# A change to a kernel

A Trainium2 kernel in raw Bass. Each change is traced through the code before it is run; then its result is given, and at the end why.

## The inputs

From the reference program:

~~~python
kernel_name = 'mk_seq_preln_d4_jaxref_r8_fb8ea1'
~~~

The reference program's inputs, by name, type and shape:

~~~text
L0_attn_x: float32 [4, 1024, 128]
L0_attn_W_Q: float32 [128, 128]
L0_attn_W_K: float32 [128, 128]
L0_attn_W_V: float32 [128, 128]
L0_attn_W_O: float32 [128, 128]
L0_ffn_w_gate: float32 [128, 8]
L0_ffn_w_expert: float32 [128, 128]
L0_ffn_b_expert: float32 [128]
L1_attn_qkv_w: float32 [3072, 128]
L1_attn_z_w: float32 [1024, 128]
L1_attn_b_w: float32 [8, 128]
L1_attn_a_w: float32 [8, 128]
L1_attn_conv_w: float32 [3072, 1, 4]
L1_attn_dt_bias: float32 [8]
L1_attn_A_log: float32 [8]
L1_attn_norm_w: float32 [128]
L1_attn_out_w: float32 [128, 1024]
L1_ffn_Wqkv: float32 [6, 128, 3072]
L1_ffn_q_scale: float32 [6, 64]
L1_ffn_k_scale: float32 [6, 64]
L1_ffn_Wo: float32 [6, 1024, 128]
L1_ffn_ln_g: float32 [6, 128]
L1_ffn_ln_b: float32 [6, 128]
L1_ffn_W1: float32 [6, 128, 682]
L1_ffn_b1: float32 [6, 682]
L1_ffn_W2: float32 [6, 341, 128]
L1_ffn_b2: float32 [6, 128]
L2_ffn_gate_w: float32 [8, 128]
L2_ffn_w1: float32 [8, 256, 128]
L2_ffn_w2: float32 [8, 128, 256]
L2_ffn_w3: float32 [8, 256, 128]
L3_attn_Wq: float32 [128, 128]
L3_attn_Wk: float32 [128, 128]
L3_attn_Wv: float32 [128, 128]
L3_attn_Wb: float32 [128, 4]
L3_attn_conv_q_w: float32 [128, 4]
L3_attn_conv_k_w: float32 [128, 4]
L3_attn_conv_v_w: float32 [128, 4]
L3_attn_local_w: float32 [128, 7]
L3_attn_mid_w: float32 [128, 25]
L3_attn_r_w1: float32 [184, 368]
L3_attn_r_b1: float32 [368]
L3_attn_r_w2: float32 [368, 16]
L3_attn_r_b2: float32 [16]
L3_attn_mix_w: float32 [4, 32]
L3_attn_onorm_w: float32 [32]
L3_attn_Wo: float32 [128, 128]
L3_ffn_router_w: float32 [8, 128]
L3_ffn_router_b: float32 [8]
L3_ffn_expert_w: float32 [8, 128, 128]
L3_ffn_expert_b: float32 [8, 128]
~~~

## The kernel

This version passes the check below. Parts that the changes do not touch are left out, as marked.

~~~python
import math
from contextlib import ExitStack
import numpy as np
import concourse.bass as bass
from concourse import mybir
F32 = mybir.dt.float32
U32 = mybir.dt.uint32
ACT = mybir.ActivationFunctionType
ALU = mybir.AluOpType
AX = mybir.AxisListType
ds = bass.ds
P = 128
BATCH = 4
BLOCKS = 8
TILES = BATCH * BLOCKS
SEQ = BLOCKS * P
G = 4
LN_EPS = 1e-5
NEG = -1e30
class Stage:
# ... lines 21 to 27 left out
    def sb(self, name, shape, dt=F32):
        return self.ctx.enter_context(self.nc.sbuf_tensor(f"{self.name}_{name}", shape, dt))
    def ps(self, name, shape=(P, 512)):
        return self.ctx.enter_context(self.nc.psum_tensor(f"{self.name}_{name}", list(shape), F32))
    def sems(self, names):
        made = {n: self.ctx.enter_context(self.nc.semaphore(f"{self.name}_{n}")) for n in names.split()}
        nums = sorted(sem.num for sem in made.values())
        starts = [n for n in nums if n - 1 not in nums]
        ends = [n + 1 for n in nums if n + 1 not in nums]
        self.ranges = [range(a, b) for a, b in zip(starts, ends)]
        return made
# ... lines 39 to 50 left out
        self.engine, self.sem, self.n = engine, sem, 0
# ... lines 52 to 57 left out
def flat(ap):
    return ap.rearrange("p a d -> p (a d)")
# ... lines 60 to 63 left out
        s = st.sems("loaded")
# ... lines 65 to 160 left out
HG = 4
# ... lines 162 to 267 left out
def causal_heads(nc, st, X, XNT, c, WT, WOT, Qtok, Ktok, Vaug, pv):
# ... lines 269 to 273 left out
    part = st.sb("part", [P, 2, 4, HG])
# ... lines 275 to 289 left out
    with nc.Block(no_gpsimd_drain=True) as block:
# ... lines 291 to 430 left out
        def _(a):
# ... lines 432 to 439 left out
            def keep(key, to):
                a.wait_ge(s["slot_full"], plan.slot[key] + 1)
                a.activation(to, slot_of(key).rearrange("p k n -> p (k n)"), ACT.Copy).then_inc(s["slot_a"], 1)
# ... lines 443 to 455 left out
            def take_sums(n, k):
                a.wait_ge(s["weighed"], n * ROUNDS0 + CHUNK_END[k] + 1)
                a.activation(sums[:, k, :], pv[:], ACT.Copy).then_inc(s["sums_out"], 1)
            def keep_ring(key, to):
                a.wait_ge(s["ring_full"], plan.ring[key] + 1)
                a.activation(to, ring_of(key), ACT.Copy).then_inc(s["ring_a"], 1)
# ... lines 462 to 501 left out
        def _(v):
# ... lines 503 to 532 left out
            def normalize(n, k):
# ... lines 534 to 540 left out
                v.tensor_tensor(O[:, n // NGRP % 2, 4 * k:4 * k + 4, g * HG * HD0:(g + 1) * HG * HD0]
                                .rearrange("p t (h d) -> p t h d", d=HD0), o[:, :, :, 0:HD0],
                                rsum[:].unsqueeze(3).broadcast_to([P, 4, HG, HD0]), ALU.mult).then_inc(s["ring_v"], 1)
# ... lines 544 to 571 left out
def l0_ffn_stage(nc, X, XNT, c, w_gate, w_expert, b_expert):
    BANKS = 4
    with Stage(nc, "f0") as st:
# ... lines 575 to 580 left out
        at = st.sb("at", [P, TILES, 8], U32)
# ... lines 582 to 587 left out
        s = st.sems("loaded logits_ready y_ready chosen shifted exps place_ready y_used chain")
        with nc.Block(no_gpsimd_drain=True) as block:
# ... lines 590 to 600 left out
            def _(pe):
# ... lines 602 to 605 left out
                def experts(g):
# ... lines 607 to 612 left out
                    last.then_inc(s["y_ready"], 1)
# ... lines 614 to 617 left out
                pe.matmul(flat(place[:]), c.upto, flat(choice[:]), start=True, stop=True).then_inc(s["place_ready"], 1)
# ... lines 619 to 621 left out
            def _(v):
# ... lines 623 to 653 left out
                for g in range(TILES // G):
                    v.wait_ge(s["y_ready"], g + 1)
# ... lines 656 to 663 left out
TAPS = 4
RMS_EPS = 1e-6
LEVELS = [1, 2, 4, 8, 16, 32, 64]
def l1_gates_stage(nc, XNT, c, a_b_wT, rows, g_all, beta_all):
    H = HEADS1
    with Stage(nc, "g1") as st:
# ... lines 670 to 673 left out
        s = st.sems("rows_ps ab_ps row_kept rate_ready lin_ready th_ready mag_ready soft_ready done chain act_chain")
        full = [P, TILES, H]
        with nc.Block(no_gpsimd_drain=True) as block:
            @block.tensor
            def _(pe):
                pe.matmul(flat(pr[:]), c.ones[0:1, :], rows, start=True, stop=True).then_inc(s["rows_ps"], 1)
# ... lines 680 to 683 left out
            def _(a):
# ... lines 685 to 688 left out
                a.activation(th[:], ab[:, :, H:], ACT.Tanh, scale=0.5).then_inc(s["th_ready"], 1)
# ... lines 690 to 693 left out
            def _(v):
# ... lines 695 to 707 left out
                step(v.tensor_scalar(beta_all[:], th[:], 0.5, 0.5, ALU.mult, ALU.add))
                v.wait_ge(s["soft_ready"], 1)
                step(v.tensor_tensor(relu[:], relu[:], mag[:], ALU.add))
                v.tensor_tensor(g_all[:], relu[:], bc[:, :, H:].broadcast_to(full), ALU.mult).then_inc(s["done"], 1)
                v.wait_ge(s["done"], 1)
        st.end_step()
def l1_attention_stage(nc, X, XNT, c, d):
    H = HEADS1
    xnt4 = XNT[:].rearrange("p (b s) -> p b s", b=BATCH)
    with Stage(nc, "a1") as outer:
        abT = outer.sb("abT", [P, 2 * H])
        load_turned(nc, "a1t", [(abT[:, 0:H], d["L1_attn_a_w"]), (abT[:, H:2 * H], d["L1_attn_b_w"])], c)
        g_all = outer.sb("g_all", [P, TILES, H])
        beta_all = outer.sb("beta_all", [P, TILES, H])
        rows = outer.sb("rows", [1, 2 * H])
        half_norm = outer.sb("half_norm", [P, 2])
        small = outer.sb("small", [P, SMALL + 1, 32])
        with Stage(nc, "a1c") as st:
            s = st.sems("loaded done")
            with nc.Block(no_gpsimd_drain=True) as block:
                @block.sync
                def _(sp):
                    sp.dma_start(rows[:, 0:H], d["L1_attn_dt_bias"].rearrange("(a d) -> a d", a=1)).then_inc(s["loaded"], 16)
                    sp.dma_start(rows[:, H:2 * H], d["L1_attn_A_log"].rearrange("(a d) -> a d", a=1)).then_inc(s["loaded"], 16)
                    sp.dma_start(half_norm[:, 0:1], d["L1_attn_norm_w"].rearrange("(d a) -> d a", a=1)).then_inc(s["loaded"], 16)
# ... lines 733 to 735 left out
                def _(v):
                    v.wait_ge(s["loaded"], 64)
                    v.tensor_scalar(half_norm[:, 1:2], half_norm[:, 0:1], 0.5, None, ALU.mult).then_inc(s["done"], 1)
# ... lines 739 to 753 stand in the diff
            s = st.sems("zeroed sums_ps decays_ready")
            sums = st.ps("sums", (P, 3, 4 * P))
            with nc.Block(no_gpsimd_drain=True) as block:
                @block.tensor
                def _(pe):
                    for n, m in enumerate((c.upto, c.after, c.ones)):
                        last = pe.matmul(sums[:, n, 0:TILES * H], m, flat(g_all[:]), start=True, stop=True)
# ... lines 761 to 768 left out
                def _(v):
                    v.memset(XT[:], 0.0)
                    v.memset(T64[:], 0.0)
                    v.memset(S[:], 0.0)
                    v.memset(hist[:, :, :, 0:TAPS - 1], 0.0)
                    v.tensor_scalar(nb_all[:], beta_all[:], -1.0, None, ALU.mult)
                    v.memset(eps[:], RMS_EPS).then_inc(s["zeroed"], 1)
# ... lines 776 to 791 stand in the diff
    N, Nc, lev = st.sb("N", four), st.sb("Nc", tiny), st.sb("lev", [P, SMALL, G, 32])
    T, XTc, Zt, Zt6 = st.sb("T", tiny), st.sb("XTc", tiny), st.sb("Zt", tiny), st.sb("Zt6", [P, G, 64])
# ... lines 794 to 806 stand in the diff
    def of_chunk(x, t):
# ... lines 808 to 813 stand in the diff
        return tuple(step - n if 0 <= step - n < CHUNKS else None for n in range(4))
    steps = CHUNKS + 3
    with nc.Block(no_gpsimd_drain=True) as block:
        @block.sync
        def _(sp):
            for n in range(HEADS1):
                if n >= 1:
                    sp.wait_ge(s["w_ps"], 2 * n)
                if n >= 2:
                    sp.wait_ge(s["conv_ready"], 2 * BLOCKS * (n - 1))
                for k in range(3):
                    at = (k * HEADS1 + n) * P
                    sp.dma_start(raw_w[:, k, :], d["L1_attn_qkv_w"][at:at + P, :]).then_inc(s["loaded"], 16)
                    sp.dma_start(taps[:, n % 2, k, :], d["L1_attn_conv_w"][at:at + P, :, :].rearrange("p a t -> p (a t)")
                                 ).then_inc(s["loaded"], 16)
                sp.dma_start(raw_w[:, 3, :], d["L1_attn_z_w"][n * P:(n + 1) * P, :]).then_inc(s["loaded"], 16)
                sp.dma_start(raw_w[:, 4, :], d["L1_attn_out_w"][:, n * P:(n + 1) * P]).then_inc(s["loaded"], 16)
        @block.tensor
        def _(pe):
            def turn_weights(n, part):
                if n is None:
                    return
                if part == 0:
                    pe.wait_ge(s["loaded"], 8 * 16 * (n + 1))
                    if n >= 1:
# ... lines 839 to 848 stand in the diff
                for b in range(G):
                    last = pe.matmul(out[:, b, :], lhs(b), rhs(b), start=True, stop=True)
                last.then_inc(sem, 1)
            def turn_four(out, src, sem):
                for b in range(G):
                    last = pe.transpose(out[:, b, :], src[:, b, :], c.ident)
                last.then_inc(sem, 1)
# ... lines 856 to 863 left out
            for step in range(steps):
# ... lines 865 to 889 left out
                def tx(n):
# ... lines 891 to 894 left out
                    if n < SMALL:
# ... lines 896 to 899 left out
                        if n == 1 and step % BLOCKS in (6, 7) and step // BLOCKS + 1 < HEADS1:
                            pe.wait_ge(s["w_ready"], 2 * (step // BLOCKS + 1) + step % BLOCKS - 5)
                        if n == 1 and e is not None:
                            pe.wait_ge(s["added"], e + 1)
                        blocks_of(bank[4], Zt, lambda p, b: XTc[p, b, :], s["x_ps"])
                    elif n == 5:
                        pe.wait_ge(s["x4_ready"], q + 1)
                        hi = quarter(1)
                        for b in range(G):
                            last = pe.matmul(bank[2][hi, b, 0:32], XT[hi, v, b, hi], Zt[hi, b, :], start=True, stop=True)
                        last.then_inc(s["t_ps"], 1)
                        for b in range(G):
                            for lo, hi in BLOCK_PAIRS:
                                last = pe.matmul(bank[4][quarter(lo), b, 0:32], Zt[quarter(hi), b, :],
                                                 XT[quarter(hi), v, b, quarter(hi)], start=True, stop=True)
                        last.then_inc(s["x_ps"], 1)
                    else:
                        pe.wait_ge(s["x5_ready"], q + 1)
                        for b in range(G):
# ... lines 919 to 942 stand in the diff
                        pe.wait_ge(s["s_used"], r)
                    pe.wait_ge(s["gatez_ready"], r + 1)
                    four_of(bank[5], lambda b: conv[:, r % 3, K, b, :], lambda b: S[:, b, :], s["kS_ps"])
                if e is not None:
                    pe.wait_ge(s["y_ready"], e + 1)
                    pe.wait_ge(s["E_ready"], min(step, CHUNKS))
                    turn_four(bank[7], y, s["yT_ps"])
                if r is not None:
                    pe.wait_ge(s["conv_ready"], 2 * r + 2)
                    four_of(bank[6], lambda b: conv[:, r % 3, QC, b, :], lambda b: S[:, b, :], s["qS_ps"])
# ... lines 953 to 966 stand in the diff
                    if q is not None or r is not None:
                        pe.wait_ge(s["x6_ready"], r + 1)
                    four_of(bank[4], lambda b: yT[:, b, :], lambda b: weights(e)[:, OUT_W, :], s["out_ps"])
                if r is not None:
                    pe.wait_ge(s["R_ready"], r + 1)
                    pe.wait_ge(s["x6_ready"], r + 1)
                    if r >= 1:
                        pe.wait_ge(s["yT_ready"], r)
                    pe.wait_ge(s["E_ready"], min(step, CHUNKS))
                    four_of(bank[7], lambda b: XT[:, r % 2, b, :], lambda b: R[:, b, :], s["u_ps"])
                zt(1)
# ... lines 978 to 984 stand in the diff
                    pe.wait_ge(s["u_ready"], r + 1)
                    pe.wait_ge(s["AT_ready"], r + 1)
                    four_of(bank[5], lambda b: AT[:, r % 2, b, :], lambda b: u[:, b, :], s["o_ps"])
# ... lines 988 to 991 left out
                if r is not None and r % BLOCKS < BLOCKS - 1:
                    four_of(bank[6], lambda b: ktok[:, r % 2, b, :], lambda b: uend[:, b, :], s["s_ps"])
                tx(2)
                if j is not None:
# ... lines 996 to 1020 stand in the diff
                turn_weights(next_head(step, 5), 0)
                turn_weights(next_head(step, 6), 1)
        @block.scalar
        def _(a):
            def keep_weights(n, part):
                if n is None:
                    return
# ... lines 1028 to 1039 stand in the diff
                        a.wait_ge(s["out_ps"], BLOCKS * (n - 1))
# ... lines 1041 to 1047 stand in the diff
                j, q, r, e = phases(step)
                def evict_z(n):
                    if q is None:
# ... lines 1051 to 1054 left out
                    if n < 6:
                        a.activation(Zt[:], bank[1][:, :, 0:32], ACT.Copy).then_inc(s["zt_ready"], 1)
                    else:
                        a.activation(Zt6[64:P], bank[1][64:P, :, 0:64], ACT.Copy).then_inc(s["zt_ready"], 1)
# ... lines 1059 to 1065 stand in the diff
                if q is not None:
                    a.wait_ge(s["N_ready"], q + 1)
                    if q >= 1:
                        a.wait_ge(s["lev_ready"], q)
                    for n in range(4):
                        last = a.activation(Nc[quarter(n)], N[quarter(n), :, quarter(n)], ACT.Copy)
                    last.then_inc(s["Nc_ready"], 1)
                if e is not None:
                    a.wait_ge(s["yT_ps"], e + 1)
                    if e >= 1:
                        a.wait_ge(s["out_ps"], e)
                    a.activation(yT[:], bank[7][:], ACT.Copy).then_inc(s["yT_ready"], 1)
                if q is not None:
                    a.wait_ge(s["ktok_ps"], q + 1)
                    a.activation(ktok[:, q % 2], bank[3][:], ACT.Copy).then_inc(s["ktok_ready"], 1)
                keep_raw(0, 0)
                evict_z(1)
                keep_raw(1, 3)
                evict_z(2)
                if r is not None:
                    a.wait_ge(s["o_done"], r + 1)
                    for b in range(G):
                        last = a.activation(osq[:, b, :], o[:, b, :], ACT.Square, accum_out=msq[:, b:b + 1])
                    last.then_inc(s["msq_ready"], 1)
                evict_z(3)
                if r is not None:
# ... lines 1092 to 1097 stand in the diff
                        a.wait_ge(s["strict_ready"], j)
                        a.wait_ge(s["incl_ready"], j)
                    a.activation(E[:], bank[7][:], ACT.Exp).then_inc(s["E_ready"], 1)
                if q is not None:
                    a.wait_ge(s["vtok_ps"], q + 1)
                    a.activation(vtok[:, q % 2], bank[3][:], ACT.Copy).then_inc(s["vtok_ready"], 1)
                if q is not None:
# ... lines 1105 to 1107 left out
                    a.activation(T64[quarter(0), :, 0:32], T[quarter(0)], ACT.Copy)
                    a.activation(T64[quarter(1), :, 32:64], T[quarter(1)], ACT.Copy).then_inc(s["T64a_ready"], 1)
                evict_z(5)
                if q is not None:
                    a.wait_ge(s["t_ps"], q + 1)
                    a.activation(T64[quarter(1), :, 0:32], bank[2][quarter(1), :, 0:32], ACT.Copy).then_inc(s["T64b_ready"], 1)
                    a.wait_ge(s["z_ps"], q + 1)
                    a.activation(gatez[:, q % 2], bank[5][:], ACT.Tanh, scale=0.5).then_inc(s["tanh_ready"], 1)
                evict_z(6)
                keep_weights(next_head(step, 5), 0)
                keep_weights(next_head(step, 6), 1)
        @block.gpsimd
# ... lines 1120 to 1135 stand in the diff
                    g.tensor_tensor(newS[:], S[:], spread(of_chunk(decays[:, 2], r), P), ALU.mult).then_inc(s["newS_ready"], 1)
                if j is not None:
                    if j >= 1:
                        g.wait_ge(s["strict_ready"], j)
                    g.tensor_tensor(sb[:], c.strict.unsqueeze(1).broadcast_to(four),
                                    spread(of_chunk(nb_all[:], j), P), ALU.mult).then_inc(s["sb_ready"], 1)
                if q is not None:
# ... lines 1143 to 1146 left out
                    g.tensor_tensor(lev[:], Nc[:].unsqueeze(1).broadcast_to([P, SMALL, G, 32]),
                                    small[:, 0:SMALL, :].unsqueeze(2).broadcast_to([P, SMALL, G, 32]),
                                    ALU.mult).then_inc(s["lev_ready"], 1)
                    g.wait_ge(s["X_ready"], LD * (q + 1))
                    g.tensor_tensor(XT[:, q % 2].rearrange("p b (k x) -> p b k x", x=32),
                                    XTc[:].unsqueeze(2).broadcast_to([P, G, 4, 32]),
                                    c.head_blocks.rearrange("p (k x) -> p k x", x=32).unsqueeze(1).broadcast_to([P, G, 4, 32]),
                                    ALU.mult).then_inc(s["x4_ready"], 1)
                if j is not None:
                    g.wait_ge(s["E_ready"], j + 1)
                    g.wait_ge(s["sb_ready"], j + 1)
                    if j >= 1:
                        g.wait_ge(s["N_ready"], j)
                    g.tensor_tensor(Estrict[:], E[:], sb[:], ALU.mult).then_inc(s["strict_ready"], 1)
                    if j >= 1:
                        g.wait_ge(s["AT_ready"], j)
# ... lines 1163 to 1168 stand in the diff
                            g.memset(hist[:, :, :, 0:T0], 0.0).then_inc(s["hist_kept"], 1)
        @block.vector
        def _(v):
            chain = Chain(v, s["chain"])
            ident = small[:, SMALL:SMALL + 1, :].broadcast_to(tiny)
            for step in range(steps):
                j, q, r, e = phases(step)
                slot = None if q is None else q % 2
# ... lines 1177 to 1189 stand in the diff
                                                      in1=into, op0=ALU.mult, op1=ALU.add)
# ... lines 1191 to 1197 stand in the diff
                    v.wait_ge(s["X_ready"], LD * q + n)
                    v.wait_ge(s["x_ps"], LX * q + n)
                    v.tensor_tensor(XTc[:], bank[4][:, :, 0:32], XTc[:], ALU.add).then_inc(s["X_ready"], 1)
                    v.wait_ge(s["X_ready"], LD * q + n + 1)
                    v.transpose(flat(T[:]), flat(XTc[:])).then_inc(s["T_ready"], 1)
# ... lines 1203 to 1206 left out
                if r is not None:
                    v.wait_ge(s["kS_ps"], r + 1)
                    chain(v.tensor_tensor(kS[:], bank[5][:], decay[0], ALU.mult))
                    v.wait_ge(s["vtok_ready"], r + 1)
                    v.tensor_tensor(R[:], vtok[:, r % 2], kS[:], ALU.subtract).then_inc(s["R_ready"], 1)
# ... lines 1212 to 1218 stand in the diff
                    v.wait_ge(s["lev_ready"], q + 1)
                    if q >= 1:
# ... lines 1221 to 1226 left out
                    v.transpose(flat(T[:]), flat(XTc[:])).then_inc(s["T_ready"], 1)
                if e is not None:
                    v.wait_ge(s["out_ps"], e + 1)
                    v.wait_ge(s["rstd_ready"], e + 1)
# ... lines 1231 to 1234 left out
                    last.then_inc(s["added"], 1)
                if r is not None:
# ... lines 1237 to 1241 left out
                    if r >= 1:
                        v.wait_ge(s["msq_ready"], r)
                    v.tensor_tensor(o[:], bank[6][:], decay[0], ALU.mult).then_inc(s["qS_used"], 1)
                grow(1)
                convolve(0, 0, 1)
                if r is not None:
                    v.wait_ge(s["o_ps"], r + 1)
                    v.wait_ge(s["qS_used"], r + 1)
                    v.tensor_tensor(o[:], bank[5][:], o[:], ALU.add).then_inc(s["o_done"], 1)
                    if r % BLOCKS < BLOCKS - 1:
                        v.wait_ge(s["s_ps"], r + 1 - r // BLOCKS)
                        v.wait_ge(s["newS_ready"], r + 1)
                        v.tensor_tensor(S[:], bank[6][:], newS[:], ALU.add).then_inc(s["s_used"], 1)
                    else:
                        v.wait_ge(s["newS_ready"], r + 1)
                        v.memset(S[:], 0.0).then_inc(s["s_used"], 1)
                grow(2)
                convolve(0, 1, T0)
                if r is not None:
                    v.wait_ge(s["o_done"], r + 1)
                    v.tensor_tensor(y[:], o[:], gatez[:, r % 2], ALU.mult).then_inc(s["y_ready"], 1)
                grow(3)
# ... lines 1264 to 1269 stand in the diff
                        last = v.tensor_copy(XT[quarter(lo), slot, :, quarter(hi)], bank[4][quarter(lo), :, 0:32])
                    last.then_inc(s["x5_ready"], 1)
# ... lines 1272 to 1274 left out
                if q is not None:
                    v.wait_ge(s["tanh_ready"], q + 1)
                    v.scalar_tensor_tensor(out=gatez[:, slot], in0=gatez[:, slot], scalar=1.0, in1=bank[5][:],
# ... lines 1278 to 1283 stand in the diff
            v.wait_ge(s["added"], CHUNKS)
    st.end_step()
DEPTH = 6
HEADSW = 16
HDW = 64
INNER = HEADSW * HDW
WINDOW = 32
# ... lines 1291 to 1299 left out
def scale_rotation(g, scaled, rope, qks):
    for n in range(2):
        last = g.tensor_tensor(scaled[:, 2 * n], rope[:, 2 * n], qks[:, n:n + 1, :].broadcast_to([P, BLOCKS + 1, HDW]), ALU.mult)
        for k in range(2):
            o, p = k * 32, 32 - k * 32
            last = g.tensor_tensor(scaled[:, 2 * n + 1, :, o:o + 32], rope[:, 2 * n + 1, :, o:o + 32],
                                   qks[:, n:n + 1, p:p + 32].broadcast_to([P, BLOCKS + 1, 32]), ALU.mult)
    return last
def l1_ffn_stage(nc, X, padded, XNT, c, d):
    Y = padded[:, 1:TILES + 1, :]
    with Stage(nc, "w") as outer:
        rope = outer.sb("rope", [P, 4, BLOCKS + 1, HDW])
        scaled = outer.sb("scaled", [P, 4, BLOCKS + 1, HDW])
# ... lines 1313 to 1321 left out
        with Stage(nc, "wc") as st:
            s = st.sems("loaded")
# ... lines 1324 to 1355 left out
        with Stage(nc, "wl") as st:
            s = st.sems("loaded scaled_ready")
            with nc.Block(no_gpsimd_drain=True) as block:
# ... lines 1359 to 1365 left out
                def _(g):
                    g.wait_ge(s["loaded"], 16 * len(attention_loads(0)))
                    scale_rotation(g, scaled, rope, qks).then_inc(s["scaled_ready"], 1)
# ... lines 1369 to 1379 left out
        with Stage(nc, "wx") as st:
            s = st.sems("added")
            with nc.Block(no_gpsimd_drain=True) as block:
                @block.vector
                def _(v):
                    v.tensor_tensor(X[:], X[:], Y, ALU.add).then_inc(s["added"], 1)
                    v.wait_ge(s["added"], 1)
            st.end_step()
def window_attention_steps(nc, st, Y, XNT, c, scaled, band, has_prev, wqkv, wo, loads):
    H, A, W = HEADSW, HEADSW // 2, P // WINDOW
# ... lines 1390 to 1395 left out
    rot, part = (XNT[:, n * 2 * INNER:(n + 1) * 2 * INNER].rearrange("p (n h d) -> p n h d", n=2, d=HDW)
# ... lines 1397 to 1412 left out
    s = st.sems("xT_ps xT_ready q_ps k_ps v_ps v_ready v_moved sq_q sq_k k_norm_in q_norm_in k_clamped q_clamped k_log q_log k_rnorm q_rnorm "
# ... lines 1414 to 1417 left out
    bank = {Q: 0, K: 2}
# ... lines 1419 to 1434 left out
    def x_of(n):
        return xT[:, n // BLOCKS % 2, n % BLOCKS * P:(n % BLOCKS + 1) * P]
    def pipeline_step(block, k, fetch=None, turn_in=None, project=None, score=None, attend=None):
        u, w = k % 2, (k + 1) % 2
        def now(engine, name, each=1):
            engine.wait_ge(s[name], each * count(name, k))
        def before(engine, name, each=1):
# ... lines 1442 to 1459 left out
        def _(g):
# ... lines 1461 to 1466 left out
            if project is not None:
                for n, (part_in, summed, rnorm_in, done) in enumerate((("k_part", "k_sum", "k_rnorm", "k_rot"),
# ... lines 1469 to 1471 left out
                    g.tensor_tensor(rot[:, at], rot[:, at], part[:, at], ALU.add).then_inc(s[summed], 1)
# ... lines 1473 to 1485 left out
        def _(a):
# ... lines 1487 to 1490 left out
            def inverse_root(n, ready, used, logged, done):
                now(a, ready)
                a.activation(log[:, n, :], norm[:, n, :], ACT.Ln, scale=LOG_SCALE).then_inc(s[logged], 1)
                now(a, logged)
                before(a, used)
                a.activation(rnorm[:, n, :], log[:, n, :], ACT.Exp, scale=-0.5, bias=unscale[:]).then_inc(s[done], 1)
            if attend is not None:
# ... lines 1498 to 1500 left out
                a.activation(flat(pc[:]), flat(sc[:]), ACT.Exp, scale=QK_SCALE).then_inc(s["probs_ready"], 1)
# ... lines 1502 to 1507 left out
            if attend is not None:
                now(a, "pT_ps")
                before(a, "o_ps")
                a.activation(flat(pT[:]), two_banks(back, 0), ACT.Copy).then_inc(s["pT_ready"], 1)
            if project is not None:
# ... lines 1513 to 1515 left out
                a.activation(v_all[:, w, :], two_banks(front, bank[K]), ACT.Copy).then_inc(s["v_ready"], 1)
                now(a, "kT_ps")
                a.activation(kT[:, w, :, WINDOW:KEYS],
                             front[:, bank[K]:bank[K] + 2, :].rearrange("p k (h n) -> p (k h) n", n=P),
                             ACT.Copy).then_inc(s["kT_ready"], 1)
            if attend is not None:
                now(a, "oT_ps")
                a.activation(flat(oT[:]), two_banks(back, 0), ACT.Copy).then_inc(s["oT_ready"], 1)
            if fetch is not None:
# ... lines 1525 to 1527 left out
                a.activation(xT[HALFW:P, buf, at + 1:at + 1 + P], front[HALFW:P, bank[Q], 0:P],
                             ACT.Copy).then_inc(s["xT_ready"], 1)
            if project is not None:
                now(a, "qT_ps")
                a.activation(qT[:, w], front[:, bank[Q]:bank[Q] + 2, :].rearrange("p k (h n) -> p (k h) n", n=P),
                             ACT.Copy).then_inc(s["qT_ready"], 1)
        @block.tensor
        def _(pe):
# ... lines 1536 to 1613 left out
            if attend is not None:
# ... lines 1615 to 1617 left out
                last.then_inc(s["out_ps"], 1)
        @block.vector
        def _(v):
# ... lines 1621 to 1642 left out
            def add_out(n):
                mine = Y[:, ds(n + 1, 1), :].rearrange("p a d -> p (a d)")
                v.wait_ge(s["out_ps"], n + 1)
                v.tensor_tensor(mine, back[:, 0, 0:P], mine, ALU.add).then_inc(s["added"], 1)
# ... lines 1647 to 1676 left out
            if attend == TILES - 1:
                add_out(attend)
                v.wait_ge(s["added"], TILES)
# ... lines 1680 to 1713 left out
def geglu_steps(nc, st, Y, c, shifts, w1, w2, b1, gb, loads, scaled, rope, qks):
# ... lines 1715 to 1724 left out
    s = st.sems("ones_set shifted stats_done aggr_done var_ready std_ready rstd_done xn_ready xn_ps xnT_ready a_ps g_ps "
# ... lines 1726 to 1866 left out
                v.tensor_tensor(Y[:, tiles_of(i), :], outp[:, i % 2], Y[:, tiles_of(i), :], ALU.add).then_inc(s["added"], 1)
# ... lines 1868 to 1883 left out
def l2_attention_stage(nc, X, XN, XNT, c):
    with Stage(nc, "a2") as st:
# ... lines 1886 to 1891 left out
        scale = st.sb("scale", [P, 2, SEQ])
# ... lines 1893 to 2037 left out
def l2_ffn_stage(nc, X, XNT, c, gate_w, w1, w2, w3):
    with Stage(nc, "f2") as outer:
# ... lines 2040 to 2050 left out
        with Stage(nc, "f2s") as st:
            full = [P, TILES, EXPERTS]
            NG = TILES // G
            lg, size, gap, first, second, rest = (st.sb(n, full) for n in ("lg", "size", "gap", "first", "second", "rest"))
# ... lines 2055 to 2057 left out
            at = st.sb("at", [P, TILES, 8], U32)
# ... lines 2059 to 2069 left out
            with nc.Block(no_gpsimd_drain=True) as block:
# ... lines 2071 to 2081 left out
                def _(pe):
# ... lines 2083 to 2095 left out
                    for i, (g, e) in enumerate(work):
                        xs = XNT[:, g * G * P:(g + 1) * G * P]
# ... lines 2098 to 2179 left out
PATHS = 4
# ... lines 2181 to 2195 left out
def l3_paths_stage(nc, outer, XN, XNT, c, d, outs):
    proj = outer.sb("proj", [P, 3, P])
    wb = outer.sb("wb", [P, HEADS3])
    taps = outer.sb("taps", [P, 3, TAPS])
# ... lines 2200 to 2224 left out
                v.tensor_scalar(taps[:], taps[:], 0.5, None, ALU.mult).then_inc(s["scaled"], 1)
# ... lines 2226 to 2237 left out
def l3_paths_steps(nc, st, XNT, c, b, proj, wb, taps, wide_taps, raw, act, qk, vh, lm, bp, nbp, rnq, k_tok, outs):
# ... lines 2239 to 2249 left out
    with nc.Block(no_gpsimd_drain=True) as block:
# ... lines 2251 to 2327 left out
        def _(v):
# ... lines 2329 to 2331 left out
            def convolve(out, src, w, taps_n, between={}):
                step(v.tensor_scalar(out, src[:, taps_n - 1:taps_n - 1 + SEQ], w[:, taps_n - 1:taps_n], None, ALU.mult))
                for i in range(taps_n - 1):
                    if i in between:
                        between[i]()
                    last = v.scalar_tensor_tensor(out=out, in0=src[:, i:i + SEQ], scalar=w[:, i:i + 1], in1=out,
                                                  op0=ALU.mult, op1=ALU.add)
                    if i < taps_n - 2:
                        step(last)
                return last
# ... lines 2342 to 2371 left out
def l3_chunk_steps(nc, st, c, small, within, qk, bp, nbp, rnq, k_tok, outs):
    H = HEADS3
# ... lines 2374 to 2376 left out
    sb, N, T, Zt = (st.sb(n, tiny) for n in ("sb", "N", "T", "Zt"))
    lev = st.sb("lev", [P, SMALL] + tiny[1:])
    AT, XT = (st.sb(n, [P, 2] + tiny[1:]) for n in ("AT", "XT"))
    S, R, u = (st.sb(n, [P, BATCH, 32]) for n in ("S", "R", "u"))
# ... lines 2381 to 2572 left out
def l3_router_stage(nc, outer, X, XNT, c, d, outs):
# ... lines 2574 to 2621 left out
    with Stage(nc, "a3s") as st:
# ... lines 2623 to 2631 left out
        part = st.sb("part", [P, PATHS, G * HEADS3, HD3])
# ... lines 2633 to 2645 left out
        with nc.Block(no_gpsimd_drain=True) as block:
# ... lines 2647 to 2743 left out
            def _(v):
# ... lines 2745 to 2750 left out
                def crosses(g, x):
                    first, count = [(0, 3), (3, 2), (5, 1)][x]
# ... lines 2753 to 2781 left out
                    v.tensor_tensor(at, outp[:], at, ALU.add).then_inc(s["added"], 1)
# ... lines 2783 to 2848 left out
def l3_ffn_stage(nc, X, XNT, c, router_w, router_b, expert_w, expert_b):
    CH = 32
    HALF = EXPERTS // 2
    with Stage(nc, "f3") as outer:
# ... lines 2853 to 2873 left out
        with Stage(nc, "f3s") as st:
# ... lines 2875 to 2877 left out
            at = st.sb("at", [P, TILES, 8], U32)
# ... lines 2879 to 2883 left out
            part = st.sb("part", [P, 2, 2, P])
# ... lines 2885 to 2964 left out
                        v.tensor_tensor(at_g, sums[:, g % 2], at_g, ALU.add).then_inc(s["added"], 1)
# ... lines 2966 to 2979 left out
def build(nc, d, out, stages):
    with ExitStack() as ctx:
        def sb(name, shape):
            return ctx.enter_context(nc.sbuf_tensor(name, shape, F32))
        X = sb("X", [P, TILES, P])
# ... lines 2985 to 2987 left out
        for k, stage in enumerate(SUBLAYERS):
            if k in stages:
                with ExitStack() as inner:
                    padded = inner.enter_context(nc.sbuf_tensor(f"XN{k}", [P, TILES + 3, P], F32))
                    XN = padded[:, 1:TILES + 1, :]
                    XNT = inner.enter_context(nc.sbuf_tensor(f"XNT{k}", [P, TILES * P], F32))
# ... lines 2994 to 3021 left out
def more_constants():
# ... lines 3023 to 3031 left out
    scale = ((half + 0.4 * HDW) / (1.4 * HDW)).astype(np.float64)[None, :] ** power[:, None]
# ... lines 3033 to 3042 left out
    first = (np.arange(BLOCKS)[None, :] * P + np.arange(P)[:, None] // WINDOW * WINDOW - WINDOW)[:, :, None]
# ... lines 3044 to 3084 left out
~~~

## The check

Each version is built for the chip and then run in the instruction-level simulator with its race detector on. The run must end, and the outputs must be finite and agree with the reference within bounds. A version can fail by a data race, a semaphore race, a deadlock, NaN or inf, wrong values, a read of memory that it has not written, or a refusal by the build. The simulator fills memory that was never written with NaN and refuses most reads of bytes that still belong to an earlier tile. The race detector takes semaphore waits and drains, with what follows from them, as order. Queue order serves between TensorE's matmuls and transposes, except in the row-tile case below; on another engine it does not order a compute instruction's write after an earlier compute instruction's read, whatever the distance. It also counts as data races, when nothing orders them, two engines on one PSUM bank and 32-partition quadrant, reads included; two matmuls from different row tiles of one tiling mode into one bank and quadrant; and two Pool instructions in which different Q7 cores both read or both write the same 16 partitions, the cores being counted from each operand's start partition. A wait on an engine's compute instruction covers its earlier compute instructions. Most reads of SBUF or PSUM bytes last written under another tensor's name are refused, padding included.

## Change 1, to the kernel above

~~~diff
--- before.py
+++ after.py
@@ -739,15 +739,14 @@
                     v.wait_ge(s["done"], 1)
             st.end_step()
         l1_gates_stage(nc, XNT, c, abT[:], rows[:], g_all, beta_all)
-        w = outer.sb("w", [P, 2, 4 + TAPS, P])
-        raw_w = outer.sb("raw_w", [P, 4 + TAPS, P])
+        w = outer.sb("w", [P, 2, 5, P])
+        raw_w = outer.sb("raw_w", [P, 5, P])
         taps = outer.sb("taps", [P, 2, 3, TAPS])
         S = outer.sb("S", [P, G, P])
-        hist = outer.sb("hist", [P, 2, G, P + TAPS - 1])
+        hist = outer.sb("hist", [P, 3, G, P + TAPS - 1])
         nb_all = outer.sb("nb_all", [P, TILES, H])
         XT = outer.sb("XT", [P, 2, G, P])
         T64 = outer.sb("T64", [P, G, 64])
-        xs = outer.sb("xs", [P, 2, G, P + TAPS - 1])
         eps = outer.sb("eps", [P, 1])
         decays = outer.sb("decays", [P, 3, TILES, H])
         with Stage(nc, "a1z") as st:
@@ -776,16 +775,16 @@
                     v.wait_ge(s["zeroed"], 1)
             st.end_step()
         with Stage(nc, "a1s") as st:
-            delta_chunk_steps(nc, st, X, xnt4, c, d, w, raw_w, taps, half_norm, S, hist, g_all, beta_all, nb_all, XT, T64, xs,
+            delta_chunk_steps(nc, st, X, xnt4, c, d, w, raw_w, taps, half_norm, S, hist, g_all, beta_all, nb_all, XT, T64,
                               eps, small, decays)
 SMALL = 5
 BLOCK_PAIRS = ((0, 1), (2, 3))
 def quarter(n):
     return slice(32 * n, 32 * n + 32)
-def delta_chunk_steps(nc, st, X, xnt4, c, d, w, raw_w, taps, half_norm, S, hist, g_all, beta_all, nb_all, XT, T64, xs, eps,
+def delta_chunk_steps(nc, st, X, xnt4, c, d, w, raw_w, taps, half_norm, S, hist, g_all, beta_all, nb_all, XT, T64, eps,
                       small, decays):
     four, tiny = [P, G, P], [P, G, 32]
-    conv = st.sb("conv", [P, 3, 2, G, P])
+    conv, vconv = st.sb("conv", [P, 3, 2, G, P]), st.sb("vconv", [P, 2, G, P])
     msq, std, rstd = (st.sb(n, [P, G]) for n in ("msq", "std", "rstd"))
     ga, E, sb, Eincl, Estrict = (st.sb(n, four) for n in ("ga", "E", "sb", "Eincl", "Estrict"))
     ktok, vtok, AT, gatez = (st.sb(n, [P, 2, G, P]) for n in ("ktok", "vtok", "AT", "gatez"))
@@ -794,13 +793,14 @@
     R, kS, u, uend = (st.sb(n, four) for n in ("R", "kS", "u", "uend"))
     o, osq, y, yT, newS = (st.sb(n, four) for n in ("o", "osq", "y", "yT", "newS"))
     bank = [st.ps(f"bank{n}", (P, G, P)) for n in range(8)]
-    s = st.sems("xs_ready raw_ps raw_copied conv_ready hist_kept ga_ready dt_ps E_ready sb_ready "
+    s = st.sems("raw_ps raw_copied conv_ready vconv_ready hist_kept ga_ready dt_ps E_ready sb_ready "
                 "strict_ready incl_ready gram_ps N_ready Nc_ready lev_ready zt_ps zt_ready t_ps T_ready "
                 "T64a_ready T64b_ready x_ps X_ready x4_ready x5_ready x6_ready ktok_ps ktok_ready vtok_ps vtok_ready z_ps tanh_ready "
                 "gatez_ready qk_ps AT_ready kS_ps qS_ps qS_used R_ready u_ps u_ready uend_ready o_ps o_done s_ps "
-                "loaded scaled w_ps w_ready newS_ready s_used msq_ready std_ready rstd_ready y_ready yT_ps yT_ready out_ps added chain")
+                "loaded w_ps w_ready newS_ready s_used msq_ready std_ready rstd_ready y_ready yT_ps yT_ready out_ps added chain")
     K, T0 = 0, TAPS - 1
     QC = 1
+    VC = 2
     LZ, LX, LD = 6, 6, 5
     CHUNKS = HEADS1 * BLOCKS
     Q_W, K_W, Z_W, OUT_W, V_W = range(5)
@@ -808,6 +808,8 @@
         return x.rearrange("p (b t) h -> p b t h", b=G)[:, :, t % BLOCKS, t // BLOCKS]
     def weights(t):
         return w[:, t // BLOCKS % 2]
+    def x_of(t):
+        return xnt4[:, :, t % BLOCKS * P:(t % BLOCKS + 1) * P]
     def next_head(step, at):
         return step // BLOCKS + 1 if step % BLOCKS == at and step // BLOCKS + 1 < HEADS1 else None
     def phases(step):
@@ -839,10 +841,9 @@
                         pe.wait_ge(s["T64b_ready"], step)
                 else:
                     pe.wait_ge(s["w_ready"], 2 * n + 1)
-                    pe.wait_ge(s["scaled"], n + 1)
                     if n >= 1:
                         pe.wait_ge(s["T64b_ready"], step)
-                for k, m in enumerate((0, 1, 3, 4) if part == 0 else (2, 5, 6, 7)):
+                for k, m in enumerate((0, 1, 3, 4) if part == 0 else (2,)):
                     last = pe.transpose(bank[2][:, k, :], raw_w[:, m, :], c.ident)
                 last.then_inc(s["w_ps"], 1)
             def four_of(out, lhs, rhs, sem):
@@ -919,24 +920,25 @@
                             last = pe.matmul(bank[4][0:64, b, 0:64], Zt6[64:P, b, :], XT[64:P, v, b, 64:P], start=True,
                                              stop=True)
                         last.then_inc(s["x_ps"], 1)
-                def vtok_part(b):
+                def raw_values():
+                    if j is None:
+                        return
+                    pe.wait_ge(s["raw_copied"], 3 * j + 1)
+                    pe.matmul(flat(bank[0][:]), weights(j)[:, V_W, :], x_of(j), start=True, stop=True).then_inc(s["raw_ps"], 1)
+                def turn_values():
                     if q is None:
                         return
-                    if b == 0:
-                        pe.wait_ge(s["ktok_ready"], q + 1)
-                        if j is not None:
-                            pe.wait_ge(s["raw_copied"], 2 * j + 2)
-                    for n in range(TAPS):
-                        last = pe.matmul(bank[3][:, b, :], xs[:, q % 2, b, n:n + P], weights(q)[:, V_W + n, :], start=(n == 0),
-                                         stop=(n == TAPS - 1))
-                    if b == G - 1:
-                        last.then_inc(s["vtok_ps"], 1)
+                    pe.wait_ge(s["ktok_ready"], q + 1)
+                    pe.wait_ge(s["vconv_ready"], q + 1)
+                    if j is not None:
+                        pe.wait_ge(s["raw_copied"], 3 * j + 2)
+                    turn_four(bank[3], vconv[:, q % 2], s["vtok_ps"])
                 if q is not None:
                     kq = conv[:, q % 3, K]
                     pe.wait_ge(s["conv_ready"], 2 * q + 1)
                     if q >= 1:
                         pe.wait_ge(s["AT_ready"], q)
-                    pe.wait_ge(s["raw_copied"], 2 * q + 1)
+                    pe.wait_ge(s["raw_copied"], 3 * (q + 1))
                     four_of(bank[0], lambda b: kq[:, b, :], lambda b: kq[:, b, :], s["gram_ps"])
                 if r is not None:
                     if r >= 1:
@@ -953,14 +955,13 @@
                 if q is not None:
                     if q >= 1:
                         pe.wait_ge(s["vtok_ready"], q)
-                    pe.wait_ge(s["raw_copied"], 2 * q + 2)
+                    pe.wait_ge(s["raw_copied"], 3 * (q + 1))
                     turn_four(bank[3], conv[:, q % 3, K], s["ktok_ps"])
                 if j is not None:
-                    pe.wait_ge(s["xs_ready"], j + 1)
                     pe.wait_ge(s["w_ready"], 2 * (j // BLOCKS) + 2)
                     if q is not None:
                         pe.wait_ge(s["N_ready"], q + 1)
-                    pe.matmul(flat(bank[0][:]), weights(j)[:, K_W, :], xs[:, j % 2, :, T0:], start=True,
+                    pe.matmul(flat(bank[0][:]), weights(j)[:, K_W, :], x_of(j), start=True,
                               stop=True).then_inc(s["raw_ps"], 1)
                 if e is not None:
                     pe.wait_ge(s["yT_ready"], e + 1)
@@ -978,7 +979,7 @@
                 if j is not None:
                     if q is not None:
                         pe.wait_ge(s["ktok_ready"], q + 1)
-                    pe.matmul(flat(bank[3][:]), weights(j)[:, Q_W, :], xs[:, j % 2, :, T0:], start=True,
+                    pe.matmul(flat(bank[3][:]), weights(j)[:, Q_W, :], x_of(j), start=True,
                               stop=True).then_inc(s["raw_ps"], 1)
                 tx(1)
                 if r is not None:
@@ -996,25 +997,24 @@
                     pe.wait_ge(s["ga_ready"], j + 1)
                     if j >= 1:
                         pe.wait_ge(s["E_ready"], j)
-                    four_of(bank[7], lambda b: ga[:, b, :], lambda b: c.upto, s["dt_ps"])
+                    pe.matmul(flat(bank[7][:]), c.after, flat(ga[:]), start=True, stop=True).then_inc(s["dt_ps"], 1)
                 zt(3)
-                vtok_part(0)
+                raw_values()
                 tx(3)
-                vtok_part(1)
+                turn_values()
                 zt(4)
-                vtok_part(2)
+                if q is not None:
+                    if r is not None:
+                        pe.wait_ge(s["o_done"], r + 1)
+                    four_of(bank[5], lambda b: x_of(q)[:, b, :], lambda b: weights(q)[:, Z_W, :], s["z_ps"])
                 tx(4)
-                vtok_part(3)
                 zt(5)
                 if q is not None:
                     pe.wait_ge(s["conv_ready"], 2 * q + 2)
                     if j is not None:
-                        pe.wait_ge(s["raw_copied"], 2 * j + 1)
+                        pe.wait_ge(s["raw_copied"], 3 * j + 3)
                     four_of(bank[0], lambda b: conv[:, q % 3, K, b, :], lambda b: conv[:, q % 3, QC, b, :], s["qk_ps"])
                     tx(5)
-                    if r is not None:
-                        pe.wait_ge(s["o_done"], r + 1)
-                    four_of(bank[5], lambda b: xs[:, q % 2, b, T0:], lambda b: weights(q)[:, Z_W, :], s["z_ps"])
                 zt(6)
                 if q is not None:
                     tx(6)
@@ -1028,12 +1028,6 @@
                 into = w[:, n % 2]
                 if part == 0:
                     a.wait_ge(s["loaded"], 8 * 16 * (n + 1))
-                    if n >= 1:
-                        a.wait_ge(s["w_ps"], 2 * n)
-                    for i in reversed(range(TAPS)):
-                        last = a.activation(raw_w[:, 2 if i == 0 else 4 + i, :], raw_w[:, 2, :], ACT.Copy,
-                                            scale=taps[:, n % 2, 2, i:i + 1])
-                    last.then_inc(s["scaled"], 1)
                 a.wait_ge(s["w_ps"], 2 * n + 1 + part)
                 if part == 0:
                     if n >= 2:
@@ -1041,7 +1035,7 @@
                     a.activation(into[:, 0:3, :], bank[2][:, 0:3, :], ACT.Copy)
                     a.activation(into[:, OUT_W, :], bank[2][:, 3, :], ACT.Copy, scale=half_norm[:, 1:2]).then_inc(s["w_ready"], 1)
                 else:
-                    a.activation(into[:, V_W:V_W + TAPS, :], bank[2][:], ACT.Copy).then_inc(s["w_ready"], 1)
+                    a.activation(into[:, V_W, :], bank[2][:, 0, :], ACT.Copy).then_inc(s["w_ready"], 1)
             keep_weights(0, 0)
             keep_weights(0, 1)
             for step in range(steps):
@@ -1059,7 +1053,7 @@
                 def keep_raw(n, at):
                     if j is None:
                         return
-                    a.wait_ge(s["raw_ps"], 2 * j + n + 1)
+                    a.wait_ge(s["raw_ps"], 3 * j + n + 1)
                     if j >= 1:
                         a.wait_ge(s["hist_kept"], j)
                     a.activation(hist[:, n, :, T0:], bank[at][:], ACT.Copy).then_inc(s["raw_copied"], 1)
@@ -1092,6 +1086,7 @@
                     a.wait_ge(s["msq_ready"], r + 1)
                     a.activation(std[:], msq[:], ACT.Sqrt, scale=1.0 / P, bias=eps[:]).then_inc(s["std_ready"], 1)
                 evict_z(4)
+                keep_raw(2, 0)
                 if j is not None:
                     a.wait_ge(s["dt_ps"], j + 1)
                     if j >= 1:
@@ -1120,16 +1115,6 @@
         def _(g):
             for step in range(steps):
                 j, q, r, e = phases(step)
-                if j is not None:
-                    if j >= 2:
-                        g.wait_ge(s["z_ps"], j - 1)
-                        g.wait_ge(s["vtok_ps"], j - 1)
-                    at = j % BLOCKS * P
-                    if at == 0:
-                        g.memset(xs[:, j % 2, :, 0:T0], 0.0)
-                        g.tensor_copy(xs[:, j % 2, :, T0:], xnt4[:, :, 0:P]).then_inc(s["xs_ready"], 1)
-                    else:
-                        g.tensor_copy(xs[:, j % 2], xnt4[:, :, at - T0:at + P]).then_inc(s["xs_ready"], 1)
                 if r is not None:
                     if r >= 1:
                         g.wait_ge(s["s_used"], r)
@@ -1163,6 +1148,7 @@
                     g.tensor_tensor(Eincl[:], E[:], c.upto.unsqueeze(1).broadcast_to(four), ALU.mult).then_inc(s["incl_ready"], 1)
                     if j < CHUNKS - 1:
                         g.wait_ge(s["conv_ready"], 2 * j + 2)
+                        g.wait_ge(s["vconv_ready"], j + 1)
                         if j % BLOCKS < BLOCKS - 1:
                             g.tensor_copy(hist[:, :, :, 0:T0], hist[:, :, :, P:P + T0]).then_inc(s["hist_kept"], 1)
                         else:
@@ -1177,13 +1163,13 @@
                 if r is not None:
                     beta = spread(of_chunk(beta_all[:], r), P)
                     decay = [spread(of_chunk(decays[:, n], r), P) for n in range(2)]
-                def convolve(n, first, end):
+                def convolve(n, first, end, begin=True):
                     if j is None:
                         return
-                    into = conv[:, j % 3, n]
-                    t = taps[:, j // BLOCKS % 2, 1 - n]
-                    if first == 0:
-                        v.wait_ge(s["raw_copied"], 2 * j + n + 1)
+                    into = vconv[:, j % 2] if n == VC else conv[:, j % 3, n]
+                    t = taps[:, j // BLOCKS % 2, 2 if n == VC else 1 - n]
+                    if first == 0 and begin:
+                        v.wait_ge(s["raw_copied"], 3 * j + n + 1)
                         chain(v.tensor_scalar(into, hist[:, n, :, T0:], t[:, T0:TAPS], None, ALU.mult))
                     for i in range(first, end):
                         last = v.scalar_tensor_tensor(out=into, in0=hist[:, n, :, i:i + P], scalar=t[:, i:i + 1],
@@ -1191,7 +1177,7 @@
                         if i < T0 - 1:
                             chain(last)
                         else:
-                            last.then_inc(s["conv_ready"], 1)
+                            last.then_inc(s["vconv_ready" if n == VC else "conv_ready"], 1)
                 def grow(n):
                     if q is None:
                         return
@@ -1212,7 +1198,7 @@
                 if j is not None:
                     if j >= 1:
                         v.wait_ge(s["dt_ps"], j)
-                    v.tensor_tensor(ga[:], c.after.unsqueeze(1).broadcast_to(four),
+                    v.tensor_tensor(ga[:], c.upto.unsqueeze(1).broadcast_to(four),
                                     spread(of_chunk(g_all[:], j), P),
                                     ALU.mult).then_inc(s["ga_ready"], 1)
                 if q is not None:
@@ -1264,6 +1250,7 @@
                 convolve(1, 0, 2)
                 grow(4)
                 convolve(1, 2, T0)
+                convolve(VC, 0, 0)
                 if q is not None:
                     v.wait_ge(s["x_ps"], LX * q + 5)
                     for lo, hi in BLOCK_PAIRS:
@@ -1278,6 +1265,7 @@
                                            op0=ALU.add, op1=ALU.mult).then_inc(s["gatez_ready"], 1)
                     v.wait_ge(s["x_ps"], LX * q + 6)
                     v.tensor_copy(XT[0:64, slot, :, 64:P], bank[4][0:64, :, 0:64]).then_inc(s["x6_ready"], 1)
+                convolve(VC, 0, T0, False)
                 if r is not None:
                     v.wait_ge(s["std_ready"], r + 1)
                     v.reciprocal(rstd[:], std[:]).then_inc(s["rstd_ready"], 1)
~~~

### Trace

1. The diff, hunk by hunk.
 - `w` and `raw_w` shrink from 8 to 5 slots, `hist` grows from 2 to 3 planes, and `xs` goes.
 - `vconv` [P, 2, G, P] is added, semaphores `xs_ready` and `scaled` go, and `vconv_ready` arrives. `VC = 2` and `x_of(t)` are new.
 - `turn_weights` part 1 transposes only `m = 2`; its `scaled` wait goes.
 - `vtok_part` becomes `raw_values` (bank 0) and `turn_values` (bank 3). The `raw_copied` and `raw_ps` counts go from 2 to 3 per chunk.
 - The `dt_ps` matmul swaps operands (bank 7). `z_ps` (bank 5) moves ahead of `tx(4)`.
 - ScalarE loses the tap scaling and gains `keep_raw(2, 0)`.
 - Pool loses the `xs` copies and gains a `vconv_ready` wait before the history copy.
 - VectorE's `convolve` gains `begin`, a `VC` branch and two calls. `ga` now uses `c.upto`.

2. Weight slots. Part 0 puts `m` = 0, 1, 3, 4 in bank 2 planes 0 to 3. Planes 0:3 go to Q_W, K_W and Z_W (0, 1, 2), and plane 3 to OUT_W = 3. Part 1 puts `m = 2` in plane 0, copied to V_W = 4. Five slots hold all of these, and the sync block fills raw_w 0 to 4 and three planes of `taps` with 8 DMAs per head, matching `8 * 16 * (n + 1)`. Part 1's `w_ready` wait of 2n+1 shows bank 2 evicted. Closed.

3. Does the swapped `dt` matmul give the same numbers? Before: out[i,t] = sum over p of after[p,i]·g[p]·upto[p,t]. After: stationary `c.after`, moving upto·g, the same sum. The output is 4×128 = 512 fp32, one 2 KiB bank, which is the limit the Trainium skill's PSUM page gives for one matmul. The values hold.

4. Bank 0 over a step. Gram waits `raw_copied` 3(q+1): at step 1 that is 3, at step 32 (counting CHUNKS as 32) 96, each the total of the finished chunks. K raw waits `N_ready` q+1. V raw waits `raw_copied` 3j+1, the K eviction. QK waits 3j+3, the V eviction. At step 0 q is None, so only K and V raw use the bank. Closed.

5. Bank 3. K tokens wait `vtok_ready` q and `raw_copied` 3(q+1); Q raw waits `ktok_ready` q+1; `turn_values` waits that, `vconv_ready` q+1 and `raw_copied` 3j+2. Bank 5: `z_ps` waits `o_done` r+1, and the next kS waits `gatez_ready`. Both are ordered.

6. Can the new waits form a cycle? PE issues V raw before `zt(4)`. ScalarE does `evict_z(4)`, then `keep_raw(2, 0)` waiting `raw_ps` 3j+3, already issued. VectorE waits 3j+3 after `grow(4)`, whose `tx(4)` needs nothing of ScalarE later than the eviction before that copy. PE's moved `o_done` wait is served by VectorE before `grow(2)`, and `o_ps` was issued earlier. `turn_values` waits for the previous step's vconv. Pool's `vconv_ready` wait of j+1 is the last work of its step, and VectorE reaches that increment without Pool's next step. No cycle appears.

7. `vconv` and `hist` reuse. Chunk j writes `vconv[:, j % 2]`, read by PE for chunk j-2 at step j-1. VectorE at step j, with r = j-2, has waited `vtok_ready` r+1, which follows that `vtok_ps`. History: Pool waits both `conv_ready` 2j+2 and `vconv_ready` j+1, so all three planes are read before it shifts them; the next `keep_raw` waits `hist_kept`. The initial memset of `hist[:, :, :, 0:TAPS - 1]` covers plane 2. These hold.

8. `convolve(VC, 0, 0)` issues the seed multiply alone through `chain`; `convolve(VC, 0, T0, False)` issues three taps, the last incrementing `vconv_ready`. `chain` has its body left out; the other two convolutions split in the same manner and rely on the same helper. The counts add up: one increment per chunk.

9. `taps` plane 2 has a new reader. Formerly ScalarE read `taps[:, n % 2, 2, i:i + 1]` once per head in the removed scaling. Now VectorE reads `taps[:, j // BLOCKS % 2, 2]` for every chunk. First read against load: ScalarE waited `loaded` for the head before the weights that feed `raw_copied`, so the first read follows the DMA.

10. What holds the overwrite back? The sync block is printed whole: for head n it waits `w_ps` 2n, and for n >= 2 `conv_ready`, `2 * BLOCKS * (n - 1)`, then writes `taps[:, n % 2, k, :]`. For n = 2 those are `w_ps` 4 and `conv_ready` 16. `w_ps` 4 comes from head 1's part 1, turned at step 6. `conv_ready` counts K and Q only: 2 per chunk, so 16 arrives with the last Q tap of chunk 7, in `convolve(1, 2, T0)`.

11. After that increment VectorE still issues, for chunk 7, `convolve(VC, 0, 0)` and `convolve(VC, 0, T0, False)`, reading `taps[:, 0, 2]`, since 7 // 8 % 2 = 0. Head 2's DMA with k = 2 writes `taps[:, 0, 2]`, the same bytes. A wait on `conv_ready` 16 covers instructions up to the Q tap, not later ones. SP waits neither `vconv_ready` nor `hist_kept`, and neither `w_ps` nor `conv_ready` at these values follows those reads.

12. Could an indirect path close it? `conv_ready` 17 would come at step 8, after VectorE's own completed V work, but the wait stops at 16. Head 3 repeats the pattern with chunk 15 and slot 1. HEADS1's definition is left out; the guards `if n >= 2` on sync and ScalarE indicate that a third head exists. The question of the old protection is settled too: the old scaling read preceded `w_ps`, so the old wait covered plane 2, and that reader has moved.

13. Weighing. Banks, values, counts and the wait cycle come out clean. The remaining fault is the unordered DMA write of V taps against VectorE's V convolution in the last chunk of head n-2. It is missing order on every schedule, so a detector working from waits should report it whatever the timing. Changed values would be a secondary effect. The forecast is a data race on `taps`.

Verdict before the run: it fails with a data race (chance of passing: 5 in 100).

### Result

The version failed with a data race.

~~~text
RaceCondition: Single-core race (core 0)
WRITE(a1_taps) without proper synchronization with prior op READ(a1_taps) which is DVE instruction #1515, but this WRITE is only synchronized with DVE instructions through #1514. The current op is SDMA packets on HWDGE queue of SP (qSPDynamicHW) engines 0,1,2,3,4,5,6,7,8,9,10,11,12,13,14,15 (#37 on engine 0).
Prior Instruction I-32840 : DVE TensorScalarPtr wait:S[a1s_raw_copied]>=24 out=[dt.float32@a1s_vconv_set+512:[[1024, 128], [1, 512]]] in=[dt.float32@a1_hist_set+1051:[[1572, 128], [131, 4], [1, 128]], dt.float32@a1_taps_set+11:[[24, 128], [1, 1]]] op0=AluOpType.mult reverse0=False op1=AluOpType.bypass reverse1=False apply_transpose=False is_tensor_scalar_addr=False is_scalar_tensor_tensor=False is_tensor_tensor_scan=False negate_second_output=False  update:S[a1s_chain]++1
Current Instruction I-10129 :  SP DMACopy out=[dt.float32@a1_taps_set+8:[[24, 128], [1, 4]]] in=[dt.float32@in_L1_attn_conv_w_dram_set+9216:[[4, 128], [1, 4]]] queue=qSPDynamicHW mode=Copy oob_is_err=True cce_op=AluOpType.bypass single_packet=False ant_dge_precooked=True  update:S[a1s_loaded]+=16
~~~

## Trying a fix

Steps 10 and 11 found it: the prior read, DVE #1515, is the V seed multiply waiting `raw_copied` 24; SP's write is ordered only through #1514. Offsets 11 and 8 are V's slot-0 taps. SP must instead await head n-2's final `vconv_ready`.

~~~diff
--- before.py
+++ after.py
@@ -823,5 +823,5 @@
                     sp.wait_ge(s["w_ps"], 2 * n)
                 if n >= 2:
-                    sp.wait_ge(s["conv_ready"], 2 * BLOCKS * (n - 1))
+                    sp.wait_ge(s["vconv_ready"], BLOCKS * (n - 1))
                 for k in range(3):
                     at = (k * HEADS1 + n) * P
~~~

`vconv_ready` rises once per chunk, on the last V tap, so 8 for head 2 covers chunk 7's V reads and VectorE's earlier K and Q reads. Head 2's weights are first needed at step 13, while that count arrives in step 7, so no deadlock should follow. The remaining risk is a second fault in later heads or left-out lines that this race hid. Chance of passing: 88 in 100.

The patched version passed the check.

The run confirms that waiting `vconv_ready` in place of `conv_ready` closes the race and that no second fault or deadlock was hidden behind it; the patched version was not run on a chip. The patch cures the fault. It orders slightly more than the race needs: head n's `raw_w` loads and its K and Q taps now wait for head n-2's V convolution too. The wait for `vconv_ready` could instead stand before the `k = 2` load of `taps` alone, but only with the `conv_ready` wait kept where it was, since that wait guards the K and Q taps.

## Why change 1 failed

A refill must be ordered, by a wait or a drain or by what follows from them, after the last compute read of the bytes it overwrites on every engine that reads them; by the check's statement, a wait on an engine's compute instruction covers its earlier compute instructions, and so not its later ones. In the passing kernel ScalarE read plane 2 before `scaled`, and part 1 of `turn_weights` waited for that before raising `w_ps`, on which SP waits.

A chip could be harmed: no printed wait keeps the DMA behind the reads, so chunk 7 could use head 2's taps (likely, not run).

The trace in hindsight. Steps 9 to 12 decided it: the moved reader of plane 2, the wait at 16, the later V reads. Step 4 has a false number: "counting CHUNKS as 32". The wait of 96 at step 32 holds, but it is not the last. The DMA's source offset is 9216/4 = 2304 = 18·128, which for k = 2 and head 2 is 2·`HEADS1` + 2 = 18, so `HEADS1` = 8 and `CHUNKS` is 64. The last Gram wait is 3·64 = 192 at step 64; the bank 0 argument is unaffected. That count rested on a left-out definition, as step 8 rested on the left-out body of `chain`. The doubt in step 12 whether a third head exists is settled by the DMA itself. The clean findings on banks and cycles agree with the patched version, which differs only in SP's wait and passed.

To carry over. When a change moves the reading of a DMA-refilled buffer to another engine or later in a step, recheck the refill's wait against the last read of every plane: here a count of K and Q convolutions did not cover V.
